# A change to a kernel

A Trainium2 kernel in raw Bass. Each change is traced through the code before it is run; then its result is given, and at the end why.

## The inputs

From the reference program:

~~~python
kernel_name = 'mk_xattn_ffn_d1_seqx_r2_35db0b'
~~~

The reference program's inputs, by name, type and shape:

~~~text
x: float32 [8, 1024, 512]
ctx_1024: float32 [8, 64, 512]
L0_xattn_ln_l_w: float32 [512]
L0_xattn_ln_l_b: float32 [512]
L0_xattn_ln_c_w: float32 [512]
L0_xattn_ln_c_b: float32 [512]
L0_xattn_Wq: float32 [512, 1024]
L0_xattn_Wkv: float32 [512, 2048]
L0_xattn_Wo: float32 [1024, 512]
L0_xattn_bo: float32 [512]
L0_ffn_clip_x: float32 [1]
L0_ffn_clip_down: float32 [1]
L0_ffn_w_gate: float32 [1408, 512]
L0_ffn_w_up: float32 [1408, 512]
L0_ffn_w_down: float32 [512, 1408]
~~~

## The kernel

This version passes the check below. Parts that the changes do not touch are left out, as marked.

~~~python
import numpy as np
import concourse.bass as bass
import concourse.mybir as mybir
from contextlib import ExitStack
fp32 = mybir.dt.float32
fp16 = mybir.dt.float16
bf16 = mybir.dt.bfloat16
i32 = mybir.dt.int32
ALU = mybir.AluOpType
ACT = mybir.ActivationFunctionType
AX = mybir.AxisListType
P = 128
NB, NTOK, D = 8, 1024, 512
SEQ, H, DH = 64, 16, 64
INNER = H * DH
FF = 1408
GT = 512
NG = NB * NTOK // GT
TT = GT // P
DC = D // P
IC = INNER // P
KT = 8
KS = SEQ // KT
FT = FF // P
NCTX = NB * SEQ
EPS = 1e-5
CLIP = 11.0
QMAX = 127.0
MAGIC = 1.5 * 2.0 ** 23
# ... lines 30 to 51 left out
def wait_apart(eng, sem, v, passed):
    if not isinstance(v, int):
        eng.wait_ge(sem, v)
        eng.sem_inc(passed)
    elif v > 0:
# ... lines 57 to 66 left out
def constants(nc, sems, keep, vecs):
    ln_l_w, ln_l_b, bo, clip_x, clip_down = vecs
    with ExitStack() as ctx:
# ... lines 70 to 95 left out
        def _(dve):
# ... lines 97 to 101 left out
            nc.vector.tensor_scalar(keep.head_cols[:], heads16[:, 0:H], 1.0 / PROB_GAIN, None, ALU.mult)
# ... lines 103 to 108 left out
            nc.vector.tensor_scalar(keep.clips[:], keep.clips[:], 1.0 / QMAX, None, ALU.mult)
        @block.scalar
        def _(act):
            act.wait_ge(loaded, 5 * 16)
            nc.scalar.activation(keep.clips[:], keep.clips[:], ACT.Exp, scale=-1.0).then_inc(sig, 1)
        @block.tensor
        def _(pe):
            pe.wait_ge(made, 5)
            nc.tensor.transpose(heads16[:, 0:H], keep.head_rows[:], keep.ident32[0:H, 0:H]).then_inc(gready, 1)
# ... lines 118 to 121 left out
def weights(nc, sems, keep, ctx_in, ln_c_w, ln_c_b, wq, wkv, wo, w_gate, w_up, kv_d, wq_d):
    with ExitStack() as ctx:
        sb = lambda n, s, d: ctx.enter_context(nc.sbuf_tensor(n, s, d))
# ... lines 125 to 143 left out
        qb = sb("q_bias", [P, IC], fp32)
        qbd = sb("q_bias_diag", [P, IC * H], fp32)
        sbr = sb("score_bias_rows", [H, NCTX], fp32)
        sel = sb("score_bias_sel", [P, NCTX], fp32)
        C, WK, WV, WQ, WO, K, V = range(7)
        sc = sb("operand_scales", [P, 7, 2], fp32)
# ... lines 150 to 157 left out
        misc = ctx.enter_context(nc.psum_tensor("misc", [P, 512], fp32))
# ... lines 159 to 161 left out
        scale_of = [sem(f"aw_scale{k}") for k in range(7)]
        hi = [sem(f"aw_hi{k}") for k in range(7)]
        lo = [sem(f"aw_lo{k}") for k in range(7)]
        biases, bias_rows, bias_all, rows_out = sem("aw_biases"), sem("aw_bias_rows"), sem("aw_bias_all"), sem("aw_rows_out")
        qb_ready = sem("aw_qb_ready")
        c_turned, c_kept, q_turned, q_kept = sem("aw_c_turned"), sem("aw_c_kept"), sem("aw_q_turned"), sem("aw_q_kept")
        kv_ready, kv_taken, kv_stored = sem("aw_kv_ready"), sem("aw_kv_taken"), sem("aw_kv_stored")
        rows_known, rows_scaled, quantised = sem("ffn_rows_known"), sem("ffn_rows_scaled"), sem("ffn_quantised")
        f_turned, f_kept, f_stored = sem("ffn_turned_ready"), sem("ffn_kept"), sem("ffn_stored")
        magic_set, c_centred, c_normed = sem("magic_set"), sem("aw_c_centred"), sem("aw_c_normed")
        kvT = w1[:, :, :, :].rearrange("p k c n -> p k (c n)").rearrange("p k (c n) -> p k c n", n=NCTX)
        kv16 = w16[:, :, :, :, :].rearrange("p k a c n -> p k (a c n)").rearrange("p k (b a c s) -> p k b a c s", b=NB, a=2, s=SEQ)
        srcs = [w_gate.rearrange("(t p) d -> p t d", p=P), w_up.rearrange("(t p) d -> p t d", p=P)]
        def piece_view(piece, buf):
# ... lines 176 to 181 stand in the diff
        def _(sp):
            def load_piece(piece):
                w, k0, nk = FFN_PIECES[piece]
                if piece >= 2:
                    sp.wait_ge(quantised, piece - 1)
                sp.dma_start(piece_view(piece, raw[:, piece % 2]), srcs[w][:, k0:k0 + nk]).then_inc(ld_f[piece % 2], 16)
            def store_ffn(w):
                sp.wait_ge(f_kept, FT * (w + 1))
                sp.dma_start(wq_d[w], turned[:]).then_inc(f_stored, 16)
            def store_kv(kind):
                sp.wait_ge(hi[K + kind], IC)
                sp.wait_ge(lo[K + kind], IC)
                sp.dma_start(kv_d[:, :, kind].rearrange("b p n -> p b n"),
                             kv16[:, kind].rearrange("p b a c s -> p b (a c s)")).then_inc(kv_stored, 16)
            sp.dma_start(cx[:], ctx_in.rearrange("b s d -> (b s) d").rearrange("(t p) d -> p t d", p=P)).then_inc(ld_c, 16)
            for k, v in enumerate((ln_c_w, ln_c_b)):
                sp.dma_start(cnorm[:, k], v.rearrange("(a n) -> a n", a=1).broadcast_to((P, D))).then_inc(ld_norm, 16)
            wk = wkv.rearrange("(c p) (k n) -> k p c n", p=P, k=2)
            sp.dma_start(w2[:], wq.rearrange("(c p) n -> p c n", p=P)).then_inc(ld_q, 16)
            sp.dma_start(w1[:, 0], wk[0]).then_inc(ld_k, 16)
            sp.dma_start(w1[:, 1], wk[1]).then_inc(ld_v, 16)
            load_piece(0)
            load_piece(1)
            sp.wait_ge(hi[WQ], DC)
            sp.wait_ge(lo[WQ], DC)
            sp.wait_ge(biases, 1)
            sp.dma_start(w2[:, :, :].rearrange("p c n -> p (c n)").rearrange("p (c n) -> p c n", c=IC),
                         wo.rearrange("(c p) n -> p c n", p=P)).then_inc(ld_o, 16)
            load_piece(2)
# ... lines 211 to 218 stand in the diff
        def _(pool):
            nc.gpsimd.memset(magic[:], MAGIC).then_inc(magic_set, 1)
            pool.wait_ge(ld_norm, 32)
            for t in range(TT):
                pool.wait_ge(c_centred, t + 1)
                nc.gpsimd.tensor_tensor(cx[:, t], cx[:, t], cnorm[:, 0], ALU.mult).then_inc(c_normed, 1)
                pool.wait_ge(c_normed, 2 * t + 1)
                nc.gpsimd.tensor_tensor(cx[:, t], cx[:, t], cnorm[:, 1], ALU.add).then_inc(c_normed, 1)
            def over_partitions(k):
                pool.wait_ge(all_max, k + 1)
                nc.gpsimd.partition_all_reduce(ag[:, k:k + 1], am[:, k:k + 1], P, bass.bass_isa.ReduceOp.max).then_inc(gathered, 1)
            for k in range(7):
                over_partitions(k)
        @block.vector
        def _(dve):
# ... lines 234 to 239 left out
            def operand_scale(k):
                n = order.index(k)
                scale, inv = sc[:, k, 0:1], sc[:, k, 1:2]
                dve.wait_ge(gathered, n + 1)
                do(nc.vector.tensor_scalar(inv, ag[:, n:n + 1], 2.0 ** -100, None, ALU.max))
                do(nc.vector.tensor_scalar(inv.bitcast(i32), inv.bitcast(i32), 0x7F800000, None, ALU.bitwise_and))
                do(nc.vector.reciprocal(scale, inv))
                nc.vector.tensor_scalar(inv, inv, 2.0 ** -OPER_TOP, None, ALU.mult).then_inc(scale_of[k], 1)
                nc.vector.tensor_scalar(scale, scale, 2.0 ** OPER_TOP, None, ALU.mult).then_inc(scale_of[k], 1)
                dve.wait_ge(scale_of[k], 2)
            def f_range(piece):
                w, k0, nk = FFN_PIECES[piece]
                scale, inv = keep.row_scale[:, w, k0:k0 + nk], row_inv[:, w, k0:k0 + nk]
                dve.wait_ge(ld_f[piece % 2], 16 * (piece // 2 + 1))
                do(nc.vector.tensor_reduce(scale, piece_view(piece, raw[:, piece % 2]), AX.X, ALU.max, apply_absolute_value=True))
                do(nc.vector.tensor_scalar(scale, scale, 1.0 / QMAX, None, ALU.mult))
                nc.vector.reciprocal(inv, scale).then_inc(rows_known, 1)
            def f_round(piece):
                n = FFN_PIECES[piece][2] * D
                dve.wait_ge(rows_scaled, tiles_before(piece + 1))
                if piece > 0:
                    dve.wait_ge(f_turned, tiles_before(piece))
                nc.vector.tensor_scalar(quant[:, 0:n], raw[:, piece % 2, 0:n], MAGIC, QMAX, ALU.subtract, ALU.min).then_inc(quantised, 1)
# ... lines 263 to 269 left out
            for t in range(TT):
                nc.vector.tensor_scalar(cx[:, t, :], cx[:, t, :], cmv[:, t, 0:1], cr[:, t:t + 1], ALU.subtract, ALU.mult).then_inc(c_centred, 1)
# ... lines 272 to 280 left out
            operand_scale(WK)
            operand_scale(C)
            do(nc.vector.tensor_tensor(kv_back[:, 0:1], sc[:, C, 1:2], sc[:, WK, 1:2], ALU.mult))
            operand_scale(WQ)
            nc.vector.tensor_scalar(wcol[:, 1], wcol[:, 0], sc[:, WQ, 0:1], None, ALU.mult).then_inc(scale_of[WQ], 1)
            dve.wait_ge(hi[C], 1)
            nc.vector.scalar_tensor_tensor(c16[:, 1], cx[:], sc[:, C, 0:1], c16[:, 0], ALU.mult, ALU.subtract).then_inc(lo[C], 1)
            def weight_low(kind):
                for c in range(DC):
                    dve.wait_ge(hi[WK + kind], c + 1)
                    nc.vector.scalar_tensor_tensor(w16[:, kind, 1, c], w1[:, kind, c], sc[:, WK + kind, 0:1], w16[:, kind, 0, c],
                                                   ALU.mult, ALU.subtract).then_inc(lo[WK + kind], 1)
# ... lines 293 to 296 left out
            operand_scale(WV)
            do(nc.vector.tensor_tensor(kv_back[:, 1:2], sc[:, C, 1:2], sc[:, WV, 1:2], ALU.mult))
            dve.wait_ge(scale_of[WQ], 3)
            for c in range(DC):
                dve.wait_ge(hi[WQ], c + 1)
                nc.vector.scalar_tensor_tensor(q16[:, 1, c], w2[:, c], wcol[:, 1, c:c + 1], q16[:, 0, c],
                                               ALU.mult, ALU.subtract).then_inc(lo[WQ], 1)
            weight_low(1)
            dve.wait_ge(biases, 1)
            do(nc.vector.memset(qbd[:], 0.0))
            do(nc.vector.tensor_scalar(qb[:], misc[:, 0:IC], DH ** -0.5, None, ALU.mult))
            nc.vector.tensor_copy(qbd[0:64, 0:IC * H:H + 2], qb[0:64, :]).then_inc(qb_ready, 1)
            nc.vector.tensor_copy(qbd[64:128, 1:IC * H:H + 2], qb[64:128, :]).then_inc(qb_ready, 1)
            f_round(0)
            f_range(1)
            def kv_range(kind):
                dve.wait_ge(kv_taken, IC * (kind + 1))
                amax_of(kvT[:, kind].rearrange("p c n -> p (c n)"), K + kind)
            def kv_low(kind):
                for c in range(IC):
                    dve.wait_ge(hi[K + kind], c + 1)
                    sv = kvT[:, kind, c, :].rearrange("p (b s) -> p b s", b=NB)
# ... lines 319 to 342 stand in the diff
                                       keep.own_row[:].rearrange("p (a s) -> p a s", a=1).broadcast_to((P, NCTX // KS, KS)),
                                       ALU.mult))
            nc.vector.tensor_reduce(keep.score_bias[:], sel[:].rearrange("p (n s) -> p n s", s=KS), AX.X, ALU.add)
            do(nc.vector.tensor_tensor(keep.score_scale[:], sc[:, WQ, 1:2], sc[:, K, 1:2], ALU.mult))
            do(nc.vector.tensor_scalar(keep.score_scale[:], keep.score_scale[:], 1.0 / (LN_GAIN * FOLD_GAIN), None, ALU.mult))
            do(nc.vector.tensor_tensor(keep.out_scale[:], sc[:, WO, 1:2], sc[:, V, 1:2], ALU.mult))
            do(nc.vector.tensor_scalar(keep.out_scale[:], keep.out_scale[:], 1.0 / (PROB_GAIN * FOLD_GAIN), None, ALU.mult))
            nc.vector.reciprocal(keep.out_unscale[:], keep.out_scale[:])
        @block.scalar
        def _(act):
            def f_scale(piece):
                w, k0, nk = FFN_PIECES[piece]
                act.wait_ge(rows_known, piece + 1)
                for k in range(nk):
                    at = piece_view(piece, raw[:, piece % 2])[:, k]
                    nc.scalar.activation(at, at, ACT.Identity, scale=row_inv[:, w, k0 + k:k0 + k + 1], bias=magic[:]).then_inc(rows_scaled, 1)
            def f_keep(first, last):
                for n in range(first, last):
                    act.wait_ge(f_turned, n + 1)
                    if n == FT:
                        act.wait_ge(f_stored, 16)
                    dst = turned[:, :].rearrange("p (c i) -> p c i", c=DC)[:, :, (n % FT) * P:(n % FT + 1) * P]
                    nc.scalar.activation(dst, tf[n % 2][:, 0:D].rearrange("p (c n) -> p c n", c=DC), ACT.Copy).then_inc(f_kept, 1)
            def weight_high(kind):
                act.wait_ge(scale_of[WK + kind], 2)
                for c in range(DC):
                    nc.scalar.activation(w16[:, kind, 0, c], w1[:, kind, c], ACT.Copy, scale=sc[:, WK + kind, 0:1]).then_inc(hi[WK + kind], 1)
            def take_kv(n):
                kind, c = n // IC, n % IC
# ... lines 372 to 374 left out
                nc.scalar.activation(kvT[:, kind, c, :], ps[n % 3][:], ACT.Copy, scale=kv_back[:, kind:kind + 1]).then_inc(kv_taken, 1)
            def kv_high(kind, chunks=range(IC)):
                act.wait_ge(scale_of[K + kind], 2)
                act.wait_ge(kv_ready, IC * (kind + 1))
                for c in chunks:
                    nc.scalar.activation(kv16[:, kind, :, 0, c, :], kvT[:, kind, c, :].rearrange("p (b s) -> p b s", b=NB),
                                         ACT.Copy, scale=sc[:, K + kind, 0:1]).then_inc(hi[K + kind], 1)
            act.wait_ge(scale_of[C], 2)
            nc.scalar.activation(c16[:, 0], cx[:], ACT.Copy, scale=sc[:, C, 0:1]).then_inc(hi[C], 1)
            weight_high(0)
            for u in range(2 * TT):
                act.wait_ge(c_turned, u + 1)
                nc.scalar.activation(cT[:, u // TT, :, (u % TT) * P:(u % TT + 1) * P],
                                     tp[u % 2][:, 0:D].rearrange("p (c n) -> p c n", c=DC), ACT.Copy).then_inc(c_kept, 1)
            act.wait_ge(magic_set, 1)
            def q_keep(u0):
                for u in range(u0, u0 + 2):
                    act.wait_ge(q_turned, u + 1)
                    nc.scalar.activation(keep.wqT16[:, u // IC, u % IC, :], tp[u % 2][:, 0:D], ACT.Copy).then_inc(q_kept, 1)
            act.wait_ge(scale_of[WQ], 3)
            for c in range(DC):
                nc.scalar.activation(q16[:, 0, c], w2[:, c], ACT.Copy, scale=wcol[:, 1, c:c + 1]).then_inc(hi[WQ], 1)
            take_kv(0)
            take_kv(1)
            weight_high(1)
            take_kv(2)
            f_scale(0)
            for n in range(3, 8):
                take_kv(n)
            f_scale(1)
# ... lines 405 to 421 stand in the diff
        @block.tensor
        def _(pe):
            def turn_ffn(first, last):
                for n in range(first, last):
                    piece = max(q for q in range(len(FFN_PIECES)) if tiles_before(q) <= n)
                    k = n - tiles_before(piece)
                    pe.wait_ge(quantised, piece + 1)
                    if n >= 2:
                        pe.wait_ge(f_kept, n - 1)
                    for c in range(DC):
                        ins = nc.tensor.transpose(tf[n % 2][:, c * P:(c + 1) * P], piece_view(piece, quant)[:, k, c * P:(c + 1) * P],
                                                  keep.ident_b[:])
                    ins.then_inc(f_turned, 1)
            def product(n):
                kind = n // IC
                if n % IC == 0:
                    pe.wait_ge(hi[WK + kind], DC)
                    pe.wait_ge(lo[WK + kind], DC)
                if n >= 3:
                    pe.wait_ge(kv_taken, n - 2)
                for c in range(DC):
                    w = slice((n % IC) * P, (n % IC + 1) * P)
# ... lines 444 to 447 left out
            for n in range(IC):
                for c in range(DC):
                    ins = nc.tensor.matmul(misc[:, n:n + 1], w2[:, c, n * P:(n + 1) * P], keep.cols[:, 1, c:c + 1],
                                           start=(c == 0), stop=(c == DC - 1))
            ins.then_inc(biases, 1)
            for u in range(2 * TT):
                pe.wait_ge((hi, lo)[u // TT][C], 1)
# ... lines 455 to 459 left out
            pe.wait_ge(c_kept, 2 * TT)
            def turn_q(u0):
                pe.wait_ge(lo[WQ], DC)
                pe.wait_ge(hi[WQ], DC)
                for u in range(u0, u0 + 2):
                    if u >= 2:
                        pe.wait_ge(q_kept, u - 1)
                    for c in range(DC):
                        w = slice((u % IC) * P, (u % IC + 1) * P)
                        ins = nc.tensor.transpose(tp[u % 2][:, c * P:(c + 1) * P], q16[:, u // IC, c, w], keep.ident_h[:])
                    ins.then_inc(q_turned, 1)
            for n in range(IC):
                product(n)
# ... lines 473 to 485 stand in the diff
            turn_ffn(FT + 6, 2 * FT)
def attention(nc, sems, keep, x_in, kv_d, fold_d, x1_d):
    with ExitStack() as ctx:
        sb = lambda n, s, d: ctx.enter_context(nc.sbuf_tensor(n, s, d))
        sem = sems
        x = sb("x", [P, 4, TT, D], fp32)
        E = sb("E", [P, KT, GT], fp32)
        p16 = sb("p16", [P, 2, 2, KT, GT], fp16)
        yT = sb("yT", [P, 2, 2, DC, GT], fp16)
        y = sb("y", [P, 2, D], fp32)
        y16 = sb("y16", [P, 2, TT, D], fp16)
        esum = sb("esum", [P, GT], fp32)
        rtok = sb("rtok", [P, TT, H], fp32)
        rexp = sb("rexp", [P, TT, H, KS], fp32)
# ... lines 500 to 502 left out
        kvb = sb("kvb", [P, 2, 2, IC, SEQ], fp16)
        bd = sb("bd", [P, 2, 2, IC, KT, 2, KS], fp16)
# ... lines 505 to 535 left out
        def wait(eng, s, v):
            if not isinstance(v, int) or v > 0:
                eng.wait_ge(s, v)
        def first(b):
            return isinstance(b, int) and b == 0
# ... lines 541 to 547 left out
        def _(sp):
# ... lines 549 to 555 left out
            def spill_fold(b, k):
                wait_apart(sp, v_lo, 8 * b + 2 * k + 2, passed)
                if k == 0:
                    wait_apart(sp, fold_loaded, 16 * IC * b, passed)
                sp.dma_start(fold_d[k].rearrange("a p q n -> p a q n"), stage[:, k]).then_inc(fold_spilled[k], 16)
            def load_fold(b):
                for k in range(4):
                    wait_apart(sp, fold_spilled[k], 16 * b + 16, passed)
                for q in range(IC):
# ... lines 565 to 599 left out
        def _(pool):
# ... lines 601 to 616 left out
            def add_up(g):
                for t in range(1, KT):
# ... lines 619 to 622 left out
                    elif t > 1:
# ... lines 624 to 646 left out
        def _(act):
            def keep_yT(g, j, t):
# ... lines 649 to 651 left out
                nc.scalar.activation(yT[:, j, :, :, t * P:(t + 1) * P],
                                     pt[:, :, :].rearrange("p a (c n) -> p a c n", c=DC), ACT.Copy).then_inc(yT_kept, 1)
            def fold_keys(b):
                for u in range(8):
                    act.wait_ge(m_psum, 8 * b + u + 1)
                    nc.scalar.activation(M2[:, 0, u // 2, :, u % 2, :], ring[u % 4][:].rearrange("p (t u) -> p t u", t=KT),
                                         ACT.Copy, scale=FOLD_GAIN).then_inc(m_hi, 1)
            def fold_values(b, q):
# ... lines 660 to 662 left out
                nc.scalar.activation(stage[:, q // 2, 0, q % 2], ring[q % 4][:], ACT.Copy, scale=FOLD_GAIN).then_inc(v_hi, 1)
            def exp(b, g, even, t):
# ... lines 665 to 669 left out
                nc.scalar.activation(E[:, t], ring[t % 4][:], ACT.Exp, scale=keep.score_scale[:], bias=sbias[:, t:t + 1]).then_inc(exps, 1)
            def high(g, j, t):
# ... lines 672 to 674 left out
                nc.scalar.activation(p16[:, j, 0, t], E[:, t], ACT.Copy).then_inc(prob_hi, 1)
            def rescale(g, slot):
                act.wait_ge(x_biased, g + 1)
                nc.scalar.activation(x[:, slot], x[:, slot], ACT.Copy, scale=keep.out_unscale[:]).then_inc(x_scaled, 1)
# ... lines 679 to 684 left out
            def batch(b, u, par, more):
                nc.scalar.activation(sbias[:], keep.score_bias[:, bass.ds(8 * b, 8)], ACT.Copy).then_inc(bias_moved, 1)
# ... lines 687 to 711 left out
        def _(dve):
# ... lines 713 to 731 left out
            def split_rows(g, slot, ts=range(TT)):
                for t in ts:
                    nc.vector.tensor_scalar(y[:, t % 2], x[:, slot, t], mv[:, t, 0:1], rs[:, t:t + 1], ALU.subtract, ALU.mult).then_inc(ln_y, 1)
# ... lines 735 to 739 left out
                    nc.vector.tensor_tensor(y16[:, 1, t], y[:, t % 2], y16[:, 0, t], ALU.subtract).then_inc(y_split, 1)
            def fold_keys(b):
                for u in range(8):
                    dve.wait_ge(m_hi, 8 * b + u + 1)
                    nc.vector.scalar_tensor_tensor(M2[:, 1, u // 2, :, u % 2, :], ring[u % 4][:].rearrange("p (t u) -> p t u", t=KT),
                                                   FOLD_GAIN, M2[:, 0, u // 2, :, u % 2, :], ALU.mult, ALU.subtract).then_inc(m_lo, 1)
            def fold_values(b, qs=range(8)):
                for q in qs:
                    dve.wait_ge(v_hi, 8 * b + q + 1)
                    nc.vector.scalar_tensor_tensor(stage[:, q // 2, 1, q % 2], ring[q % 4][:], FOLD_GAIN, stage[:, q // 2, 0, q % 2],
                                                   ALU.mult, ALU.subtract).then_inc(v_lo, 1)
# ... lines 751 to 753 left out
            def invert(g):
                dve.wait_ge(dens, g + 1)
                nc.vector.reciprocal(rtok[:].rearrange("p t h -> p (t h)"), pd[:, 0:TT * H]).then_inc(rdens, 1)
                dve.wait_ge(rdens, 2 * g + 1)
                nc.vector.tensor_copy(rexp[:], rtok[:].rearrange("p t (h a) -> p t h a", a=1).broadcast_to((P, TT, H, KS))).then_inc(rdens, 1)
# ... lines 759 to 763 left out
            def low(g, j, t):
                dve.wait_ge(prob_hi, 8 * g + t + 1)
                nc.vector.tensor_tensor(p16[:, j, 1, t], E[:, t], p16[:, j, 0, t], ALU.subtract).then_inc(prob_lo, 1)
# ... lines 767 to 859 left out
        def _(pe):
# ... lines 861 to 880 left out
            def denominators(g):
                pe.wait_ge(sums, 7 * g + 7)
                wait(pe, prob, 8 * g)
                for t in range(TT):
                    ins = nc.tensor.matmul(pd[:, t * H:(t + 1) * H], esum[:, t * P:(t + 1) * P], keep.head_cols[:], start=True, stop=True)
# ... lines 886 to 891 left out
            def fold_keys(b):
                pe.wait_ge(bd_ready, 8 * b + 4)
                for u in range(8):
# ... lines 895 to 900 left out
                    for q in range(4):
                        pair = 4 * half + q
                        w = slice(c * P, (c + 1) * P)
                        ins = split_products(nc, out[:, :, q, :], keep.wqT16[:, 0, pair, w], keep.wqT16[:, 1, pair, w],
                                             bdf[:, pair, :].rearrange("p (t s) -> p t s", t=KT),
                                             bdf[:, IC + pair, :].rearrange("p (t s) -> p t s", t=KT), True, True)
                    ins.then_inc(m_psum, 1)
            def fold_values(b, q):
# ... lines 909 to 914 left out
                split_products(nc, ring[q % 4][:], bdf[:, 2 * IC + q, :], bdf[:, 3 * IC + q, :],
                               keep.wo16[:, 0, q], keep.wo16[:, 1, q], True, True).then_inc(v_psum, 1)
            def output(g, j, b, t):
                if t == 0 and j == 0:
                    pe.wait_ge(fold_loaded, 16 * IC * (b + 1))
# ... lines 920 to 962 left out
def ffn(nc, sems, keep, wq_d, w_down, x1_d, h_d, out):
    with ExitStack() as ctx:
        sb = lambda n, s, d: ctx.enter_context(nc.sbuf_tensor(n, s, d))
        sem = sems
        w = sb("w", [P, 3, FT * D], bf16)
        gate_scale = sb("gate_scale", [P, FT], fp32)
        rowq = sb("rowq", [P, NG * TT], fp32)
        rtmp = sb("rtmp", [P, NG * TT], fp32)
        rvar = sb("rvar", [P, NG * TT], fp32)
        far = sb("far", [P, NG * TT], fp32)
        one = sb("one", [P, 8], fp32)
        hscale = sb("hscale", [P, FT], fp32)
        hmax = sb("hmax", [P, FT], fp32)
        hmax_g = sb("hmax_g", [P, FT], fp32)
        down = sb("down", [P, D], fp32)
# ... lines 978 to 983 stand in the diff
        xqT = sb("xqT", [P, 2, DC, GT], bf16)
        sg = sb("sg", [P, 4, GT], fp32)
# ... lines 986 to 992 stand in the diff
        wg = w[:, 0].rearrange("p (c i) -> p c i", c=DC)
        wu = w[:, 1].rearrange("p (c i) -> p c i", c=DC)
        wd = w[:, 2].rearrange("p (t n) -> p t n", t=FT)
        passed = sem("passed_f")
        w_loaded = [sem(f"w_loaded{k}") for k in range(3)]
        d_known, d_scaled, d_rounded, d_turned, d_kept, d_diag, d_spread = (
            sem("d_known"), sem("d_scaled"), sem("d_rounded"), sem("d_turned"), sem("d_kept"), sem("d_diag"), sem("d_spread"))
        step, range_in, range_all = sem("f_step"), sem("range_in"), sem("range_all")
        a_loaded = [sem("a_loaded0"), sem("a_loaded1")]
        x_step, x_rounded, x_turned, x_kept = sem("x_step"), sem("x_rounded"), sem("x_turned"), sem("x_kept")
        gates, ups, silus, hs, reaches, hmaxs = sem("gates"), sem("ups"), sem("silus"), sem("hs"), sem("reaches"), sem("hmaxs")
        h_stored = [sem("h_stored0"), sem("h_stored1")]
# ... lines 1005 to 1011 left out
        NPAIR = NG // 2
        PAIR = 2 * FT
        TURN_AT = (6, 7, 8, 9)
# ... lines 1015 to 1017 left out
        def wait(eng, s, v):
            if not isinstance(v, int) or v > 0:
                eng.wait_ge(s, v)
        def over_pairs(eng, pair):
            pair(0, True, (0, 1), True)
            with eng.Fori(1, NPAIR - 2) as b:
                pair(b, True, (0, 1), True)
            pair(NPAIR - 2, True, (2, 3), False)
            pair(NPAIR - 1, False, (0, 1), False)
        def over_quads(eng, quad):
            quad(0, True)
            with eng.Fori(1, NG // 4 - 1) as i:
                quad(i, True)
            quad(NG // 4 - 1, False)
# ... lines 1032 to 1040 stand in the diff
        @block.sync
        def _(sp):
            def load_a(g, j, b):
                wait_apart(sp, x_rounded, 2 * b - 1 + j, passed)
                sp.dma_start(xa[:, j], x1_d[g]).then_inc(a_loaded[j], 16)
            def load_h(i, k):
                wait_apart(sp, h_rounded, 2 * (4 * i + k - 3), passed)
                sp.dma_start(hb[:, (2 + k) % 4], h_d[group_at(i, k)]).then_inc(h_loaded[(2 + k) % 4], 16)
            def load_r(i, k):
                slot = (2 + k) % 4
                wait_apart(sp, out_stored[slot], 16 * i, passed)
                sp.dma_start(xa[:, slot], x1_d[group_at(i, k)]).then_inc(r_loaded[slot], 16)
            load_a(0, 0, 0)
# ... lines 1054 to 1056 left out
            sp.dma_start(draw, w_down.rearrange("(c p) i -> p c i", p=P)).then_inc(w_loaded[2], 16)
            def up_pair(b, more, slots, store):
                for j in range(2):
                    if more:
                        load_a(2 * b + 2 + j, j, b + 1)
                    if store:
                        wait_apart(sp, hs, FT * (2 * b + j + 1), passed)
                        sp.dma_start(h_d[2 * b + j], hb[:, slots[j]]).then_inc(h_stored[j], 16)
# ... lines 1065 to 1069 left out
            for j in range(2):
                sp.wait_ge(h_stored[j], 16 * (NPAIR - 2))
            def down_quad(i, more):
                for k in range(4):
                    if more:
                        load_h(i + 1, k)
                    wait_apart(sp, added, 4 * (4 * i + k) + 4, passed)
                    slot = (2 + k) % 4
                    sp.dma_start(og[group_at(i, k)], xa[:, slot]).then_inc(out_stored[slot], 16)
                    if k == 0:
                        load_r(i, 3)
                    elif more:
                        load_r(i + 1, k - 1)
            over_quads(sp, down_quad)
            for k in range(4):
                sp.wait_ge(out_stored[k], 16 * NG // 4)
        @block.gpsimd
# ... lines 1087 to 1095 stand in the diff
                    pool.wait_ge(r_loaded[slot], 16 * i + 16)
                    for t in range(TT):
                        pool.wait_ge(down_taken, 4 * q + t + 1)
                        nc.gpsimd.tensor_tensor(xa[:, slot, t], xa[:, slot, t], sg[:, t], ALU.add).then_inc(added, 1)
            over_quads(pool, down_quad)
        @block.scalar
        def _(act):
            def keep_x(g, j, t):
                act.wait_ge(x_turned, 4 * g + t + 1)
                if t == 0:
                    wait(act, ups, FT * (g - 1))
                nc.scalar.activation(xqT[:, j, :, t * P:(t + 1) * P], px[t % 2][:, 0:D].rearrange("p (c n) -> p c n", c=DC),
                                     ACT.Copy).then_inc(x_kept, 1)
            def silu(b, m):
                n = PAIR * b + m
                act.wait_ge(gates, n + 1)
                wait(act, hs, n - since(m, 4) + 1)
                nc.scalar.activation(sg[:, m % 4], pg[m % 2][:], ACT.Silu, scale=gate_scale[:, m % FT:m % FT + 1]).then_inc(silus, 1)
            act.wait_ge(scales_ready, 1)
            act.wait_ge(magic_set, 1)
            for t in range(TT):
                keep_x(0, 0, t)
            def up_pair(b, more, slots, store):
                for m in range(PAIR):
                    silu(b, m)
                    j, i = m // FT, m % FT
                    if i in TURN_AT and (j == 0 or more):
                        keep_x(2 * b + j + 1, 1 - j, TURN_AT.index(i))
                    if first_pair(b) and m in D_SCALE:
# ... lines 1125 to 1131 stand in the diff
            over_pairs(act, up_pair)
            act.wait_ge(down_scales, 1)
            def down_quad(i, more):
                for k in range(4):
                    slot = (2 + k) % 4
                    wait(act, h_loaded[slot], 16 * i)
                    for m in range(FT):
                        nc.scalar.activation(hb[:, slot, m], hb[:, slot, m], ACT.Identity, scale=hscale[:, m:m + 1], bias=magic[:]).then_inc(h_scaled, 1)
            over_quads(act, down_quad)
        @block.vector
        def _(dve):
            do = Counter(dve, step)
            rows = keep.rows
# ... lines 1145 to 1147 left out
            do(nc.vector.tensor_tensor(far[:], rows[:, :, 2], rows[:, :, 0], ALU.subtract))
            do(nc.vector.tensor_tensor(rtmp[:], rows[:, :, 0], rows[:, :, 3], ALU.subtract))
# ... lines 1150 to 1160 left out
            def round_x(g, j, b, parts):
                if 0 in parts:
                    dve.wait_ge(a_loaded[j], 16 * b + 16)
                    for t in range(TT):
                        k = 4 * g + t
                        col = slice(k, k + 1) if isinstance(k, int) else bass.ds(k, 1)
                        nc.vector.tensor_scalar(xa[:, j, t], xa[:, j, t], rows[:, col, 0], rowq[:, col], ALU.subtract, ALU.mult).then_inc(x_step, 1)
                if 1 in parts:
                    dve.wait_ge(x_step, 5 * g + 4)
                    nc.vector.tensor_scalar(xa[:, j], xa[:, j], QMAX, -QMAX - 1.0, ALU.min, ALU.max).then_inc(x_step, 1)
                if 2 in parts:
                    dve.wait_ge(x_step, 5 * g + 5)
                    wait(dve, x_turned, 4 * g)
                    nc.vector.tensor_scalar(xq[:], xa[:, j], MAGIC, MAGIC, ALU.add, ALU.subtract).then_inc(x_rounded, 1)
            def hidden(b, m, slots):
                n = PAIR * b + m
                dve.wait_ge(silus, n + 1)
                dve.wait_ge(ups, n + 1)
                nc.vector.tensor_tensor(hb[:, slots[m // FT], m % FT], pu[m % 4][:], sg[:, m % 4], ALU.mult).then_inc(hs, 1)
            def reach(b, m, slots):
                dve.wait_ge(hs, PAIR * b + m + 1)
                i = m % FT
                nc.vector.tensor_reduce(hmax_g[:, i:i + 1], hb[:, slots[m // FT], i], AX.X, ALU.max, apply_absolute_value=True).then_inc(reaches, 1)
            round_x(0, 0, 0, range(3))
            def down_range(c):
                dve.wait_ge(w_loaded[2], 16)
                do(nc.vector.tensor_reduce(drow[:, 0, c:c + 1], draw[:, c], AX.X, ALU.max, apply_absolute_value=True))
# ... lines 1188 to 1201 stand in the diff
                            reach(b, FT * j + i - 1, slots)
                        if i in (2, 3, 4) and (j == 0 or more):
                            round_x(g + 1, 1 - j, b + j, (i - 2,))
# ... lines 1205 to 1212 stand in the diff
            over_pairs(dve, up_pair)
            dve.wait_ge(hmaxs, NG)
            do(nc.vector.tensor_tensor(hmax[:], hmax[:], hscale[:], ALU.mult))
            nc.vector.tensor_reduce(one[:, 1:2], hmax[:], AX.X, ALU.max).then_inc(range_in, 1)
            dve.wait_ge(range_all, 2)
            do(nc.vector.tensor_tensor(one[:, 6:7], one[:, 5:6], keep.clips[:, 1:2], ALU.mult))
            do(nc.vector.reciprocal(one[:, 7:8], one[:, 6:7]))
            nc.vector.tensor_scalar(hscale[:], hscale[:], one[:, 7:8], None, ALU.mult).then_inc(down_scales, 1)
            dve.wait_ge(d_spread, 1)
            do(nc.vector.tensor_scalar(down[:], pg[0][:], one[:, 6:7], None, ALU.mult))
            def round_h(i, k):
                q, slot = 4 * i + k, (2 + k) % 4
                for n, (m0, m1) in enumerate(HALVES):
                    dve.wait_ge(h_scaled, FT * q + m1)
                    wait(dve, downs, 4 * (q - 1))
                    nc.vector.tensor_scalar(hq[:, k % 2, m0:m1], hb[:, slot, m0:m1], MAGIC, QMAX, ALU.subtract, ALU.min).then_inc(h_step, 1)
                    dve.wait_ge(h_step, 2 * q + n + 1)
                    nc.vector.tensor_scalar(hq[:, k % 2, m0:m1], hq[:, k % 2, m0:m1], -QMAX - 1.0, None, ALU.max).then_inc(h_rounded, 1)
# ... lines 1231 to 1235 left out
            def down_quad(i, more):
                for k in range(4):
                    if k < 3:
                        round_h(i, k + 1)
                    elif more:
# ... lines 1241 to 1245 left out
        def _(pe):
            def turn(g, t):
                if t == 0:
                    pe.wait_ge(x_rounded, g + 1)
                wait(pe, x_kept, 4 * g + t - 1)
# ... lines 1251 to 1253 left out
            def up(b, m):
                n = PAIR * b + m
                j, i = m // FT, m % FT
                if i == 0:
                    pe.wait_ge(x_kept, 4 * (2 * b + j) + 4)
                at = slice(i * P, (i + 1) * P)
                wait(pe, silus, n - 1)
                if m == 0 and isinstance(b, int) and b == 0:
                    pe.wait_ge(w_loaded[0], 16)
                    pe.wait_ge(w_loaded[1], 16)
                for c in range(DC):
                    ins = nc.tensor.matmul(pg[m % 2][:], wg[:, c, at], xqT[:, j, c], start=(c == 0), stop=(c == DC - 1))
                ins.then_inc(gates, 1)
                wait(pe, hs, n - since(m, 4) + 1)
                for c in range(DC):
                    ins = nc.tensor.matmul(pu[m % 4][:], wu[:, c, at], xqT[:, j, c], start=(c == 0), stop=(c == DC - 1))
                ins.then_inc(ups, 1)
            for t in range(TT):
                turn(0, t)
            def up_pair(b, more, slots, store):
                for m in range(PAIR):
# ... lines 1275 to 1288 stand in the diff
                                ins = nc.tensor.transpose(px[u % 2][:, c * P:(c + 1) * P], dq[:, c, u * P:(u + 1) * P], keep.ident_b[:])
                            ins.then_inc(d_turned, 1)
            over_pairs(pe, up_pair)
            pe.wait_ge(silus, NG * FT)
            pe.wait_ge(d_diag, DC)
            for c in range(DC):
                ins = nc.tensor.matmul(pg[0][:, c * P:(c + 1) * P], ones[:], diag[:, c], start=True, stop=True)
            ins.then_inc(d_spread, 1)
            pe.wait_ge(d_kept, FT)
            def down_tile(q, j, t):
                wait(pe, down_taken, 4 * (q - 1) + t + 1)
                for m in range(FT):
                    if t == 0 and m in (0, HALVES[1][0]):
# ... lines 1302 to 1309 left out
def program(nc, x, ctx_in, ln_l_w, ln_l_b, ln_c_w, ln_c_b, wq, wkv, wo, bo, clip_x, clip_down, w_gate, w_up, w_down, out):
    with ExitStack() as ctx:
        sb = lambda n, s, d: ctx.enter_context(nc.sbuf_tensor(n, s, d))
        keep = Kept()
        keep.ident32 = sb("ident32", [P, P], fp32)
        keep.ident_h = sb("ident_h", [P, P], fp16)
        keep.ident_b = sb("ident_b", [P, P], bf16)
        keep.head_cols = sb("head_cols", [P, H], fp32)
        keep.head_rows = sb("head_rows", [H, P], fp32)
        keep.own_row = sb("own_row", [P, KS], fp32)
        keep.cols = sb("norm_cols", [P, 2, DC], fp32)
        keep.bo = sb("bo", [P, D], fp32)
        keep.clips = sb("clips", [P, 2], fp32)
        keep.row_scale = sb("row_scale", [P, 2, FT], fp32)
        keep.score_bias = sb("score_bias", [P, NCTX // KS], fp32)
        keep.score_scale = sb("score_scale", [P, 1], fp32)
        keep.out_scale = sb("out_scale", [P, 1], fp32)
        keep.out_unscale = sb("out_unscale", [P, 1], fp32)
        keep.rows = sb("x1_rows", [P, NG * TT, 4], fp32)
        wq_d = nc.dram_tensor("ffn_weights", [2, P, FT * D], bf16).ap()
        kv_d = nc.dram_tensor("kv_parts", [NB, P, 2, 2 * IC * SEQ], fp16).ap()
# ... lines 1331 to 1337 left out
        with ExitStack() as fold:
            keep.wqT16 = fold.enter_context(nc.sbuf_tensor("wqT16", [P, 2, IC, D], fp16))
            keep.wo16 = fold.enter_context(nc.sbuf_tensor("wo16", [P, 2, IC, D], fp16))
# ... lines 1341 to 1365 left out
~~~

## The check

Each version is built for the chip and then run in the instruction-level simulator with its race detector on. The run must end, and the outputs must be finite and agree with the reference within bounds. A version can fail by a data race, a semaphore race, a deadlock, NaN or inf, wrong values, a read of memory that it has not written, or a refusal by the build. The simulator fills memory that was never written with NaN and refuses most reads of bytes that still belong to an earlier tile.

## Change 1, to the kernel above

~~~diff
--- before.py
+++ after.py
@@ -176,6 +176,7 @@
             return buf[:, 0:FFN_PIECES[piece][2] * D].rearrange("p (t d) -> p t d", d=D)
         def wo32(c):
             return w2[:, c].rearrange("p (k n) -> p k n", k=2)
+        F_TURN = ((0, 2), (2, 4), (4, 6), (6, 6), (6, 8), (8, 10), (10, 11), (11, 11))
         tiles_before = lambda piece: sum(nk for _, _, nk in FFN_PIECES[:piece])
         block = ctx.enter_context(nc.Block())
         @block.sync
@@ -211,8 +212,8 @@
             load_piece(3)
             store_ffn(0)
             store_kv(0)
+            store_kv(1)
             store_ffn(1)
-            store_kv(1)
             sp.wait_ge(f_stored, 32)
             sp.wait_ge(kv_stored, 32)
         @block.gpsimd
@@ -319,24 +320,24 @@
                     nc.vector.scalar_tensor_tensor(kv16[:, kind, :, 1, c, :], sv, sc[:, K + kind, 0:1], kv16[:, kind, :, 0, c, :],
                                                    ALU.mult, ALU.subtract).then_inc(lo[K + kind], 1)
             kv_range(0)
-            f_round(1)
             operand_scale(K)
             f_range(2)
+            f_round(1)
             kv_low(0)
             dve.wait_ge(ld_o, 16)
             amax_of(w2[:, :, :].rearrange("p c n -> p (c n)"), WO)
+            operand_scale(WO)
             f_round(2)
             f_range(3)
-            operand_scale(WO)
-            dve.wait_ge(bias_rows, 1)
-            nc.vector.tensor_copy(sbr[:], misc[0:H, :]).then_inc(rows_out, 1)
             for c in range(DC):
                 dve.wait_ge(hi[WO], c + 1)
                 nc.vector.scalar_tensor_tensor(keep.wo16[:, 1, 2 * c:2 * c + 2], wo32(c), sc[:, WO, 0:1],
                                                keep.wo16[:, 0, 2 * c:2 * c + 2], ALU.mult, ALU.subtract)
             kv_range(1)
+            dve.wait_ge(bias_rows, 1)
+            nc.vector.tensor_copy(sbr[:], misc[0:H, :]).then_inc(rows_out, 1)
+            operand_scale(V)
             f_round(3)
-            operand_scale(V)
             kv_low(1)
             dve.wait_ge(bias_all, 1)
             do(nc.vector.tensor_tensor(sel[:].rearrange("p (n s) -> p n s", s=KS), misc[:].rearrange("p (n s) -> p n s", s=KS),
@@ -405,17 +406,18 @@
             for n in range(IC):
                 take_kv(IC + n)
                 q_keep(2 * n)
-                f_keep(2 * n, min(2 * n + 2, FT))
+                f_keep(*F_TURN[n])
                 if n == 1:
                     kv_high(0, range(4))
                 elif n == 2:
                     kv_high(0, range(4, 8))
-                elif n == 4:
+                elif n == 3:
                     f_scale(2)
+                elif n == 5:
+                    act.wait_ge(scale_of[WO], 2)
+                    for c in range(DC):
+                        nc.scalar.activation(keep.wo16[:, 0, 2 * c:2 * c + 2], wo32(c), ACT.Copy, scale=sc[:, WO, 0:1]).then_inc(hi[WO], 1)
             f_scale(3)
-            act.wait_ge(scale_of[WO], 2)
-            for c in range(DC):
-                nc.scalar.activation(keep.wo16[:, 0, 2 * c:2 * c + 2], wo32(c), ACT.Copy, scale=sc[:, WO, 0:1]).then_inc(hi[WO], 1)
             f_keep(FT, FT + 6)
             kv_high(1)
             f_keep(FT + 6, 2 * FT)
@@ -473,13 +475,11 @@
             for n in range(IC):
                 product(IC + n)
                 turn_q(2 * n)
-                turn_ffn(2 * n, min(2 * n + 2, FT))
-                if n == 1:
-                    pe.wait_ge(qb_ready, 2)
-                    pe.wait_ge(kv_taken, IC)
-                    for c in range(IC):
-                        ins = nc.tensor.matmul(misc[0:H, :], qbd[:, c * H:(c + 1) * H], kvT[:, 0, c, :], start=(c == 0), stop=(c == IC - 1))
-                    ins.then_inc(bias_rows, 1)
+                turn_ffn(*F_TURN[n])
+            pe.wait_ge(qb_ready, 2)
+            for c in range(IC):
+                ins = nc.tensor.matmul(misc[0:H, :], qbd[:, c * H:(c + 1) * H], kvT[:, 0, c, :], start=(c == 0), stop=(c == IC - 1))
+            ins.then_inc(bias_rows, 1)
             turn_ffn(FT, FT + 6)
             pe.wait_ge(rows_out, 1)
             nc.tensor.matmul(misc[:], keep.head_rows[:], sbr[:], start=True, stop=True).then_inc(bias_all, 1)
@@ -978,6 +978,7 @@
         magic = sb("magic_f", [P, 1], fp32)
         ones = sb("ones", [P, P], fp32)
         diag = sb("scale_diag", [P, DC, P], fp32)
+        dq = sb("down_quant", [P, DC, FF], bf16)
         drow = sb("down_rows", [P, 2, DC], fp32)
         xa = sb("xa", [P, 4, TT, D], fp32)
         xq = sb("xq", [P, TT, D], bf16)
@@ -986,7 +987,6 @@
         hb = sb("hb", [P, 4, FT, GT], fp32)
         hq = w[:, 0:2].rearrange("p j (i n) -> p j i n", n=GT)
         draw = hb[:, 2].rearrange("p i n -> p (i n)").rearrange("p (c i) -> p c i", c=DC)
-        dq = hb[:, 3].rearrange("p i n -> p (i n)").bitcast(bf16)[:, 0:DC * FF].rearrange("p (c i) -> p c i", c=DC)
         pg = [ctx.enter_context(nc.psum_tensor(f"pg{i}", [P, 512], fp32)) for i in range(2)]
         pu = [ctx.enter_context(nc.psum_tensor(f"pu{i}", [P, 512], fp32)) for i in range(4)]
         px = [ctx.enter_context(nc.psum_tensor(f"px{i}", [P, 1024], bf16)) for i in range(2)]
@@ -1032,9 +1032,11 @@
         def group_at(i, k):
             return 4 * i + k - 4 if not isinstance(i, int) or i > 0 else NG - 4 + k
         HALVES = ((0, 6), (6, FT))
-        D_RANGE, D_SCALE, D_ROUND, D_TURN = (5, 6, 7, 8), (6, 7, 8, 9), (8, 9, 10, 11), (12, 13, 14, 15, 16)
+        D_RANGE, D_SCALE, D_TURN = (6, 9, 12, 19), (7, 10, 13, 20), (12, 13, 14, 15, 16)
         def first_pair(b):
             return isinstance(b, int) and b == 0
+        def turning_pair(b):
+            return isinstance(b, int) and b == NPAIR - 2
         def d_units(m):
             u = 2 * D_TURN.index(m)
             return range(u, FT if m == D_TURN[-1] else u + 2)
@@ -1087,9 +1089,16 @@
         def _(pool):
             nc.gpsimd.memset(magic[:], MAGIC).then_inc(magic_set, 1)
             nc.gpsimd.memset(ones[:], 1.0).then_inc(magic_set, 1)
-            for k in range(2):
+            def over_partitions(k):
                 pool.wait_ge(range_in, k + 1)
                 nc.gpsimd.partition_all_reduce(one[:, 4 + k:5 + k], one[:, k:k + 1], P, bass.bass_isa.ReduceOp.max).then_inc(range_all, 1)
+            def down_round(c):
+                pool.wait_ge(d_scaled, c + 1)
+                nc.gpsimd.tensor_scalar(dq[:, c], draw[:, c], MAGIC, QMAX, ALU.subtract, ALU.min).then_inc(d_rounded, 1)
+            over_partitions(0)
+            for c in range(DC):
+                down_round(c)
+            over_partitions(1)
             def down_quad(i, more):
                 for k in range(4):
                     q, slot = 4 * i + k, (2 + k) % 4
@@ -1125,7 +1134,7 @@
                         c = D_SCALE.index(m)
                         act.wait_ge(d_known, c + 1)
                         nc.scalar.activation(draw[:, c], draw[:, c], ACT.Identity, scale=drow[:, 1, c:c + 1], bias=magic[:]).then_inc(d_scaled, 1)
-                    if first_pair(b) and m in D_TURN:
+                    if turning_pair(b) and m in D_TURN:
                         for u in d_units(m):
                             act.wait_ge(d_turned, u + 1)
                             nc.scalar.activation(wd[:, u], px[u % 2][:, 0:D], ACT.Copy).then_inc(d_kept, 1)
@@ -1188,14 +1197,13 @@
                 do(nc.vector.tensor_scalar(drow[:, 0, c:c + 1], drow[:, 0, c:c + 1], 1.0 / QMAX, None, ALU.mult))
                 nc.vector.reciprocal(drow[:, 1, c:c + 1], drow[:, 0, c:c + 1]).then_inc(d_known, 1)
                 nc.vector.tensor_scalar(diag[:, c], keep.ident32[:], drow[:, 0, c:c + 1], None, ALU.mult).then_inc(d_diag, 1)
-            def down_round(c):
-                dve.wait_ge(d_scaled, c + 1)
-                nc.vector.tensor_scalar(dq[:, c], draw[:, c], MAGIC, QMAX, ALU.subtract, ALU.min).then_inc(d_rounded, 1)
             def up_pair(b, more, slots, store):
                 for j in range(2):
                     g = 2 * b + j
                     if slots[j] < 2:
                         wait(dve, h_stored[j], 16 * b if store else 16 * (b - 1))
+                    elif j == 0:
+                        dve.wait_ge(d_rounded, DC)
                     for i in range(FT):
                         hidden(b, FT * j + i, slots)
                         if i > 0:
@@ -1205,8 +1213,6 @@
                         m = FT * j + i
                         if first_pair(b) and m in D_RANGE:
                             down_range(D_RANGE.index(m))
-                        if first_pair(b) and m in D_ROUND:
-                            down_round(D_ROUND.index(m))
                     reach(b, FT * j + FT - 1, slots)
                     dve.wait_ge(reaches, FT * (g + 1))
                     nc.vector.tensor_tensor(hmax[:], hmax[:], hmax_g[:], ALU.max).then_inc(hmaxs, 1)
@@ -1275,14 +1281,14 @@
                     up(b, m)
                     j, i = m // FT, m % FT
                     if i in TURN_AT and (j == 0 or more):
-                        if first_pair(b) and m == FT + TURN_AT[0]:
+                        if turning_pair(b) and m == FT + TURN_AT[0]:
                             pe.wait_ge(d_kept, FT)
                         turn(2 * b + j + 1, TURN_AT.index(i))
-                    if first_pair(b) and m in D_TURN:
+                    if turning_pair(b) and m in D_TURN:
                         pe.wait_ge(d_rounded, DC)
                         for u in d_units(m):
                             if u < 2:
-                                pe.wait_ge(x_kept, 2 * TT)
+                                pe.wait_ge(x_kept, 8 * b + 8)
                             else:
                                 pe.wait_ge(d_kept, u - 1)
                             for c in range(DC):
~~~

### Trace

1. The diff, hunk by hunk.
- `F_TURN` added: FFN turn ranges per loop trip.
- SP: `store_kv(1)` now precedes `store_ffn(1)`.
- DVE weights: `f_range(2)` before `f_round(1)`; `operand_scale(WO)` before `f_round(2)`; the `sbr` copy after `kv_range(1)`; `operand_scale(V)` before `f_round(3)`.
- ACT: `f_keep(*F_TURN[n])`; `f_scale(2)` at n=3; the WO highs at n=5.
- PE: turns by `F_TURN`; the score-bias matmul leaves n=1 for after the loop and loses `pe.wait_ge(kv_taken, IC)`.
- ffn: `dq` becomes its own tensor instead of a view of `hb[:, 3]`; `D_RANGE`/`D_SCALE` move; `D_ROUND` goes.
- Pool takes `down_round` between the two reductions.
- ACT and PE do the down-weight turns in pair NPAIR-2; DVE waits `d_rounded` before writing slot 2.

2. Does DVE block at `f_range(2)` before `f_round(1)`? It needs `ld_f[0]` at 32, so `load_piece(2)`, which waits `quantised` 1 from `f_round(0)`. Ahead of it on SP stand waits on `hi[WQ]`, `lo[WQ]`, `biases`, all met before DVE passes `dve.wait_ge(biases, 1)`. It runs. The `FFN_PIECES` line is left out; `turn_ffn(FT, FT + 6)` and the empty range at n=3 fit sizes 6, 5, 6, 5 (tiles_before 0, 6, 11, 17).

3. `f_round(1)` wants `rows_scaled` 11 and `f_turned` 6. `f_scale(1)` precedes the ACT loop. PE trips 0, 1, 2 turn tiles 0..5, all of piece 0, needing `quantised` 1. Tile 5 wants `f_kept` 4, given by ACT trip 1. ACT trip 1 also runs `kv_high(0, range(4))`, wanting `scale_of[K]` 2, which DVE gives before `f_range(2)`. So `f_turned` reaches 6 and `quantised` 2. Trip 3 has (6, 6), nothing; trip 4 turns 6, 7 with `quantised` 2 available.

4. ACT n=3, `f_scale(2)`: `rows_known` 3 comes from `f_range(2)`, ahead of anything on DVE needing ACT trip 3. It writes `raw[:, 0]`, loaded after piece 0 was rounded and already range-read. No overlap.

5. ACT n=5 waits `scale_of[WO]` 2. DVE on the way: `kv_low(0)` wants `hi[K]` 8 (ACT trips 1, 2), then `ld_o`, `amax_of`, `operand_scale(WO)`. The maxima still come in order K, WO, V, so the Pool's `all_max` counts still match. Had the scale stayed after `f_round(2)`, a cycle would exist: `f_round(2)` wants `f_turned` 11 from PE trip 6, whose `product(14)` wants only `kv_taken` 12 but whose tile 10 wants `f_kept` 9, given at ACT trip 5 before the WO wait. Even that order would survive; the new one is freer still.

6. `f_round(2)`: `rows_scaled` 17 from ACT n=3; `f_turned` 11 from PE n=6. `f_range(3)`: `load_piece(3)` needs `quantised` 2. The WO low loop needs `hi[WO]` 1..4 from ACT n=5. `kv_range(1)` needs `kv_taken` 16 from ACT n=7, which waits only for PE `product(15)` and `turn_q(14)`. All reachable.

7. The removed `kv_taken` wait: are `kvT[:, 0]` bytes ordered for the bias matmul? `product(15)` performs `pe.wait_ge(kv_taken, n - 2)`, 13, above IC=8, earlier on the same engine. `qb_ready` 2 remains; it follows DVE's read of `misc[:, 0:IC]`, completed through `do`, so rewriting `misc` is ordered. No printed line overwrites `kvT[:, 0]` afterwards: `take_kv(8..15)` writes kind 1. The DVE copy waits `bias_rows`, and PE waits `rows_out` before the second `misc` matmul.

8. Tail of the weights block. PE after the bias matmul turns 11..16 with `quantised` 3. ACT `f_scale(3)` has `rows_known` 4; `f_keep(11, 17)` wants `f_stored` 16, and SP's `store_ffn(0)` needs `f_kept` 11 from ACT n=6, then follows `load_piece(3)`. DVE: `bias_rows`, `operand_scale(V)`, `f_round(3)` (`rows_scaled` 22, `f_turned` 17). ACT then `kv_high(1)`, feeding `kv_low(1)`; PE turns 17..21 with `quantised` 4. SP `store_kv(1)` waits `hi[V]`, `lo[V]` at 8, neither of which needs `store_ffn(1)`. `kv_stored` is read only at 32, both stores' total, so mixing DMA increments is harmless.

9. Space in ffn. `w` 33792, `xa` 32768, `hb` 90112, `xq` 4096, `xqT` and `sg` 8192 each, `down`, `diag` 2048 each, `ones` 512, small ones about 1270, plus `dq` 4·1408·2 = 11264: about 194300 bytes. Kept tensors add about 5100, giving 199400 against about 212992 usable. The `fold` tensors (32768) could not have been alive here in the passing code either: 188100 + 32768 exceeds the limit. Some 13 KiB stay free.

10. `nc.gpsimd.tensor_scalar(dq[:, c], draw[:, c], MAGIC, QMAX, ...)`: both operands SBUF, fp32 in, bf16 out, integers up to 127 in magnitude, exact in bf16. The Trainium skill's GPSIMD page bars PSUM, not this. A Pool instruction reading what another Q7 core just wrote is a hazard; here input comes from ACT under `d_scaled` c+1, and each core keeps its partitions. Consumers wait `d_rounded`, the completion count.

11. Pool order: `over_partitions(0)` needs `range_in` 1; its increment sits in left-out DVE lines, but the ffn scales need it before pair work. `down_round(0..3)` follows `d_scaled`. `over_partitions(1)` needs `range_in` 2, set by DVE after all pairs. DVE's slot-2 wait on `d_rounded` 4 comes in pair 6, while the Pool has nothing ahead that needs pair 6. No cycle.

12. `D_RANGE` 6, 9, 12, 19 against `D_SCALE` 7, 10, 13, 20: ACT at m=7 waits `d_known` 1, set by DVE at m=6, which needs `silus` and `ups` 7 only. Last: DVE at m=19 needs `silus` 20, issued before ACT's m=20 wait. Each goes through.

13. Pair 6 turning. `over_pairs` calls `pair(NPAIR - 2, ...)` with an int, so `turning_pair` holds on all engines. PE at m=12: `x_kept` 8·6+8 = 56 = groups 0..13, kept during j=0 at i=6..9, so px is free. Units 0..9 in pairs, then `range(8, 11)` at m=16: 11 units. u=10 waits `d_kept` 9; ACT keeps u=8 after `d_turned` 9. At m=17 PE waits `d_kept` 11 before `turn(14, 0)` reuses px. `wd` is `w[:, 2]`, read only in the down phase behind `pe.wait_ge(d_kept, FT)`.

14. Slots 2 and 3. DVE writes `hb[:, 2]` in pair 6 j=0 after `d_rounded` 4, so every `draw` access has ended. `hb[:, 3]` no longer holds `dq`, so PE's reads of `dq` at m=12..16 of that very pair are not overwritten by DVE's slot 3 writes. The separate tensor is what makes the late turn sound.

15. Forecast: no fault found. The riskiest access is DVE's write of `hb[:, 2]` over the Pool's source, closed by `dve.wait_ge(d_rounded, DC)`; next is the bias matmul without its own wait, closed by `pe.wait_ge(kv_taken, n - 2)` in `product`. The remaining risk is in left-out lines. A pass is expected.

Verdict before the run: it passes the check (chance of passing: 87 in 100).

### Result

The version passed the check.

## Why change 1 passed

A near version failed with a data race:

~~~text
RaceCondition: Single-core race (core 0)
WRITE(hb) without proper synchronization with prior op READ(hb) which is Pool instruction #220, but this WRITE is only synchronized with Pool instructions through #218.
Prior Instruction I-7927 :  PL TensorScalarPtr wait:S[d_scaled]>=1 out=[dt.bfloat16@down_quant_set:[[5632, 128], [1, 1408]]] in=[dt.float32@hb_set+11264:[[22528, 128], [1, 1408]], 12582912, 127] op0=AluOpType.subtract reverse0=False op1=AluOpType.min reverse1=False apply_transpose=False is_tensor_scalar_addr=False is_scalar_tensor_tensor=False is_tensor_tensor_scan=False negate_second_output=False  update:S[d_rounded]++1
[cut]
~~~

From that version to this one:

~~~diff
--- before.py
+++ after.py
@@ -1203,4 +1203,6 @@
                     if slots[j] < 2:
                         wait(dve, h_stored[j], 16 * b if store else 16 * (b - 1))
+                    elif j == 0:
+                        dve.wait_ge(d_rounded, DC)
                     for i in range(FT):
                         hidden(b, FT * j + i, slots)
~~~

The place most likely to break is the handover of `hb[:, 2]`. `draw` is a view of that slot. The change moves `down_round` from DVE to Pool, so Pool reads `draw[:, c]` in fp32 while DVE, at pair NPAIR-2 with slots (2, 3), writes `hb[:, 2]` through `hidden`. In the earlier passing kernel the reader and the later writer were both on DVE, whose own waits on its later increments (`hs`, `reaches`) covered the read.

The line that now orders them is `elif j == 0: dve.wait_ge(d_rounded, DC)`. DC is 4 and Pool increments `d_rounded` once per chunk, so DVE passes only after all four reads complete.

The near version differs only by lacking that wait. Its message names a Pool `TensorScalarPtr` that reads `hb_set+11264` (element 2·11·512, the start of slot 2) under `d_scaled>=1`, which is `down_round(0)`, against a WRITE of `hb` synchronised with Pool only through #218, not #220. The writer is likely `hidden(6, 0)`; the message does not name it. PE's own `d_rounded` wait stands at m = 12 of that pair, after DVE's first slot-2 write, so it cannot help.

The rule comes from the message and the code: a write needs a wait covering the other engine's earlier read.

On a chip. No chip run of this version is shown, and a pass in the simulator leaves that open.

The trace in hindsight. The forecast was right. Step 14 decided it: slot 2 is written only after `d_rounded` 4.

Step 5 is false in "a cycle would exist": tile 10 needs `f_kept` 9, which ACT trip 5 gives before its WO wait, as the step's own next words show.

Step 12 is false in "needs `silus` and `ups` 7 only": `down_range` also waits `w_loaded[2]` 16.

Step 13 is false in "Units 0..9 in pairs": the pairs are units 0..7 at m = 12..15, then 8, 9, 10 at m = 16.

Step 2 inferred the `FFN_PIECES` sizes and step 11 assumed the first `range_in` increment; both rested on left-out lines. The pass settles these doubts for the simulator.

To carry over. When a step that reads a reused buffer moves to another engine, check that the engine which later overwrites that buffer waits on the new reader's completion count before its first write, since waits on its own increments no longer cover that read.
